# A change to a kernel

A Trainium2 kernel in raw Bass. Each change is traced through the code before it is run; then its result is given, and at the end why.

## The inputs

From the reference program:

~~~python
kernel_name = 'mk_vit_tower_d2_tok_img1024_r4_b76f5e'
~~~

The reference program's inputs, by name, type and shape:

~~~text
x: float32 [64, 3, 96, 96]
L0_tok_W_lin: float32 [256, 768]
L0_tok_b_lin: float32 [256]
L0_tok_class_token: float32 [1, 1, 256]
L0_tok_position_embeddings: float32 [1, 37, 256]
L0_attn_W_up: float32 [256, 256]
L0_attn_b_up: float32 [256]
L0_attn_conv_w: float32 [128, 3]
L0_attn_conv_b: float32 [128]
L0_attn_W_delta: float32 [128, 128]
L0_attn_b_delta: float32 [128]
L0_attn_W_B: float32 [128, 64]
L0_attn_b_B: float32 [64]
L0_attn_W_C: float32 [128, 64]
L0_attn_b_C: float32 [64]
L0_attn_A_log: float32 [128, 64]
L0_attn_D_skip: float32 [128]
L0_attn_W_down: float32 [128, 256]
L0_attn_b_down: float32 [256]
L0_ffn_gate_weight: float32 [8, 256]
L0_ffn_gate_bias: float32 [8]
L0_ffn_up_weights: float32 [8, 128, 256]
L0_ffn_down_weights: float32 [8, 256, 128]
L0_ffn_shared_up_weight: float32 [512, 256]
L0_ffn_shared_down_weight: float32 [256, 512]
L1_attn_W_dq: float32 [256, 64]
L1_attn_W_uq: float32 [64, 256]
L1_attn_W_dkv: float32 [256, 64]
L1_attn_W_uk: float32 [64, 256]
L1_attn_W_uv: float32 [64, 256]
L1_attn_W_o: float32 [256, 256]
L1_ffn_Wr: float32 [256, 8]
L1_ffn_br: float32 [8]
L1_ffn_W1: float32 [8, 256, 512]
L1_ffn_b1: float32 [8, 512]
L1_ffn_W2: float32 [8, 512, 256]
L1_ffn_b2: float32 [8, 256]
~~~

## The kernel

This version passes the check below. Parts that the changes do not touch are left out, as marked.

~~~python
from contextlib import ExitStack
import concourse.bass as bass
from concourse import mybir
P = 128
NI, L = 64, 37
NP = L - 1
T = NI * L
IC = 8
CH = IC * L
NCH = NI // IC
D, HALVES = 256, 2
FK = 6
# ... lines 13 to 50 left out
ds = bass.ds
# ... lines 52 to 56 left out
         ("before", P), ("not_first", E8 * TT), ("tile_ends", TT), ("one8", E8), ("slot_tile", ST),
# ... lines 58 to 78 left out
def build(nc, small, dense, patches, w_lin, a_rows, up0, dn0, w1, w2, b1, b2, gates_dram, slots,
          rows_dram, delta_dram, h_dram, gate_dram, out):
    with ExitStack() as ctx:
        def sb(name, shape, dt=F32):
            return ctx.enter_context(nc.sbuf_tensor(name, shape, dt))
        def sem(name):
            return ctx.enter_context(nc.semaphore(name))
        RING = SLOTS * STEP
        REST = 16608
        mem = sb("mem", [P, RING + REST])
        AREA = 30720
        def at(off, words, dt=F32):
            v = mem[:, off:off + words]
            return v if dt == F32 else v.bitcast(dt)
        def home(off, words, dt=F32):
            assert off + words <= REST
            return at(RING + off, words, dt)
        hT = home(0, HALVES * T).rearrange("p (a i l) -> p a i l", a=HALVES, i=NI)
        hF = hT.rearrange("p a i l -> p a (i l)")
        hT0 = at(16704, HALVES * T).rearrange("p (a i l) -> p a i l", a=HALVES, i=NI)
        hF0 = hT0.rearrange("p a i l -> p a (i l)")
        xn = home(4736, HALVES * TP).rearrange("p (a t) -> p a t", a=HALVES)
        gflat = home(9600, 2 * E8 * CH)
# ... lines 102 to 107 stand in the diff
        posb = sb("posb", [P, HALVES, L])
        lg = sb("lg", [P, TT, E8])
        sc = sb("sc", [P, TT, E8])
        rt1 = sb("rt1", [P, TT, E8])
        rt2 = sb("rt2", [P, TT, E8])
        rt2b = sb("rt2b", [P, TT, E8])
        pairs = sb("pairs", [P, TT, 2, 6])
        gsum = sb("gsum", [P, TT, 2])
        gsel = sb("gsel", [P, TT, 2])
        red = sb("red", [P, TT])
        area = mem[:, 0:AREA]
        a_off = [0]
        def carve(words, dt=F32):
            v = area[:, a_off[0]:a_off[0] + words]
            a_off[0] += words
            assert a_off[0] <= AREA, a_off[0]
            return v if dt == F32 else v.bitcast(dt)
# ... lines 125 to 146 left out
        a_stat = home(0, 4096, BF16).rearrange("p (g e n) -> p g e n", g=P // 8, e=4)
        delta_in = [home(4096 + n * 1024, 1024, BF16).rearrange("p (g t) -> p g t", g=P // 8) for n in range(2)]
        dx_in = [home(6144 + n * 1280, 1024, BF16).rearrange("p (m x n) -> p m x n", m=GROUPS, x=4)
                 for n in range(INJ)]
        b_in = [home(6144 + n * 1280 + 1024, 256, BF16).rearrange("p (m n) -> p m n", m=GROUPS)
                for n in range(INJ)]
        yF = home(9984, T)
        y3 = yF.rearrange("p (i l) -> p i l", i=NI)
        c_win = home(12352, SLOTS * 256)
        c_win4 = c_win.rearrange("p (s j w) -> p s j w", s=2 * SLOTS, j=4)
        c_all = home(14400, PAIRS * L).rearrange("p (q l) -> p q l", q=PAIRS)
        y_rows = [home(15584 + n * 512, 512) for n in range(2)]
# ... lines 159 to 210 left out
        ps = ctx.enter_context(nc.psum_tensor("ps", [P, 8, 512], F32))
        def S(name):
            o, w = AT[name]
            return sm[:, o:o + w]
        def W(name):
            o, w = WAT[name]
            return wd[:, o:o + w]
        ident = S("ident")
        w_up = W("w_up").rearrange("p (k n) -> p k n", k=2)
        gate_w = W("gate_w").rearrange("p (k n) -> p k n", k=2)
        w_r = W("w_r").rearrange("p (k n) -> p k n", k=2)
        w_dqkv = W("w_dqkv").rearrange("p (k n) -> p k n", k=2)
        w_u = W("w_u")
        w_o = W("w_o").rearrange("p (k n) -> p k n", k=2)
        small_in, dense_in, patches_first = sem("small_in"), sem("dense_in"), sem("patches_first")
        lin_in = [sem("lin_in0"), sem("lin_in1")]
        patches_in = [sem("patches_in0"), sem("patches_in1")]
        ffn0_in, ffn1_in = sem("ffn0_in"), sem("ffn1_in")
# ... lines 229 to 235 stand in the diff
        zc_ps, z_copied, c_copied = sem("zc_ps"), sem("z_copied"), sem("c_copied")
        soft_step, delta_ready, dx_ready = sem("soft_step"), sem("delta_ready"), sem("dx_ready")
        right_ready, soft_abs = sem("right_ready"), sem("soft_abs")
        a_in, a_exp, a_step, a_ready = sem("a_in"), sem("a_exp"), sem("a_step"), sem("a_ready")
        b_ps, b_biased, b_split = sem("b_ps"), sem("b_biased"), sem("b_split")
        dx_ps, piece_copied, piece_cut = sem("dx_ps"), sem("piece_copied"), sem("piece_cut")
        h_out, gate_out, kept_back = sem("h_out"), sem("gate_out"), sem("kept_back")
        zeros_set = sem("zeros_set")
        delta_out, factors_out = sem("delta_out"), sem("factors_out")
        delta_loaded = [sem("delta_loaded0"), sem("delta_loaded1")]
        inject_in = [sem(f"inject_in{n}") for n in range(INJ)]
        decay_ps, decayed = sem("decay_ps"), sem("decayed")
        injected, multed, added = sem("injected"), sem("multed"), sem("added")
        window, read_ps = sem("window"), sem("read_ps")
        y_evicted, y_turned, y_copied = sem("y_evicted"), sem("y_turned"), sem("y_copied")
        y_added, y_gated = sem("y_added"), sem("y_gated")
        down_ps, scan_h = sem("down_ps"), sem("scan_h")
# ... lines 253 to 281 left out
        wo_ps, attn_h = sem("wo_ps"), sem("attn_h")
# ... lines 283 to 293 left out
                    step(NCH - 2 + cj, cj, p, False, cj == 0)
            last()
        def ahead(c, cj, p, d):
            return (c, cj, p + d) if p + d < 4 else (c + 1, 1 - cj, p + d - 4)
        def tile(i, u):
            return i * 4 + (u + 2), u % 2, (u + 2) % 4
        def half(i, u):
            return i * 2 + (u + 2) // 2
        def quarter(i, u):
            return i + (u + 2) // 4
        def slot_tiles(eng, step):
            for u in range(-2, 4):
                step(0, u)
            with eng.Fori(1, ST // 4 - 1) as i:
                for u in range(4):
                    step(i, u)
            for u in range(4):
# ... lines 311 to 329 stand in the diff
            nc.scalar.activation(sq[:, j, :, :], xn[:, :, ds(c * CH, CH)],
                                 ACT.Square).then_inc(LN["squared"], 1)
        def act_rstd(act, s, c, j, bank):
            act.wait_ge(LN["var"], LN_FROM[s] + c + 1)
            act.wait_ge(LN["normed"], LN_FROM[s] + c + 1)
            nc.scalar.activation(rstd[:, j, :], ps[:, bank, 0:CH], ACT.Ln,
                                 bias=S("eps")).then_inc(LN["logvar"], 1)
            act.wait_ge(LN["logvar"], LN_FROM[s] + c + 3)
            nc.scalar.activation(rstd[:, j, :], rstd[:, j, :], ACT.Exp,
                                 scale=-0.5).then_inc(LN["rstd"], 1)
        def dve_center(dve, s, c, bank):
            h = hF0 if s == "scan" else hF
            dve.wait_ge(LN["mean"], LN_FROM[s] + c + 1)
# ... lines 343 to 348 stand in the diff
            nc.vector.tensor_tensor(xn[:, :, ds(c * CH, CH)], xn[:, :, ds(c * CH, CH)],
                                    bc(rstd[:, j, :], 1, HALVES),
                                    ALU.mult).then_inc(LN["normed"], 1)
        def staged(eng, step, lag):
            first = lag + lag % 2
            for k in range(first):
                step(k, k % 2, lambda d: k >= d)
            with eng.Fori(first // 2, NCH // 2) as i:
                for j in range(2):
                    step(i * 2 + j, j, lambda d: True)
            for k in range(NCH, NCH + lag):
                step(k, k % 2, lambda d: k - d < NCH)
        def logit_cols(c):
            return ds(c * CH, CH + (TP - T if isinstance(c, int) and c == NCH - 1 else 0))
        def pe_logits(pe, s, ln, c, bank, w):
            cols = logit_cols(c)
            n = CH + (TP - T if isinstance(c, int) and c == NCH - 1 else 0)
            pe.wait_ge(LN["normed"], LN_FROM[ln] + c + 3)
            if not (isinstance(c, int) and c == 0):
                pe.wait_ge(s["logits_copied"], c)
            for k in range(HALVES):
                mm = nc.tensor.matmul(ps[0:E8, bank, 0:n], w[:, k, :], xn[:, k, cols],
                                      start=(k == 0), stop=(k == HALVES - 1))
            mm.then_inc(s["logits"], 1)
        def act_logits(act, s, c, bank):
            cols = logit_cols(c)
            n = CH + (TP - T if isinstance(c, int) and c == NCH - 1 else 0)
            act.wait_ge(s["logits"], c + 1)
            nc.scalar.activation(cwT[:, cols], ps[0:E8, bank, 0:n],
# ... lines 378 to 404 left out
        def piece(c, j, nt):
            if isinstance(c, int) and c < 2:
# ... lines 407 to 409 left out
        def pieces(c, nt):
            return E8 if isinstance(c, int) and c < 2 else nt
        def pe_up(w, row0, cols, bank):
            for k in range(HALVES):
                mm = nc.tensor.matmul(ps[:, bank, 0:CH], w[:, k, row0:row0 + P], xn[:, k, cols],
                                      start=(k == 0), stop=(k == HALVES - 1))
            return mm
        def pe_shared(pe, s, up_w, dn_w):
            for g in range(2 * 4 + 2):
                if g < 8:
                    if g >= 3:
                        pe.wait_ge(s["shared_relu"], g - 2)
                    pe_up(up_w, (E8 + g % 4) * P, ds(g // 4 * CH, CH),
                          5 + g % 3).then_inc(s["shared_up"], 1)
                if g >= 2:
                    g -= 2
                    pe.wait_ge(s["shared_hid"], g + 1)
                    for m in range(HALVES):
                        nc.tensor.matmul(ps[:, 1 + 2 * (g // 4) + m, 0:CH],
                                         dn_w[:, E8 + g % 4, m * P:(m + 1) * P], hid2[:, g % 3, :],
                                         start=(g % 4 == 0), stop=False, skip_group_check=True)
        def act_shared(act, s):
            for g in range(8):
                act.wait_ge(s["shared_up"], g + 1)
                nc.scalar.activation(hid[:, g % 3, :], ps[:, 5 + g % 3, 0:CH],
                                     ACT.Relu).then_inc(s["shared_relu"], 1)
                act.wait_ge(s["shared_relu"], g + 1)
                nc.scalar.activation(hid2[:, g % 3, :], hid[:, g % 3, :],
                                     ACT.Square).then_inc(s["shared_hid"], 1)
        def pe_moe(pe, s, ln, nt, up_w, dn_w):
# ... lines 440 to 446 stand in the diff
                if not on(0):
                    return
                n = pieces(c, nt)
# ... lines 450 to 456 stand in the diff
                        pe.wait_ge(s["relu"], g + 1)
                        pe_up(up_w, j * P, ds(c * CH, CH), 5 + b).then_inc(s["up"], 1)
                    if j == 0:
                        pe.wait_ge(s["h"], c + 1)
                    if j >= 2:
                        g, b = piece(c, j - 2, nt)
                        pe.wait_ge(s["hid"], g + 4)
                        for m in range(HALVES):
                            mm = nc.tensor.matmul(ps[:, 1 + 2 * cj + m, 0:CH],
                                                  dn_w[:, j - 2, m * P:(m + 1) * P], hid2[:, b, :],
                                                  start=(j == 2 and n == nt), stop=(j == n + 1),
                                                  skip_group_check=True)
                mm.then_inc(s["down"], 1)
            staged(pe, step, 1)
            return norm_mean
        def act_exp(act, ready, done, sign):
            act.wait_ge(ready, 1)
# ... lines 474 to 478 left out
                    return
                n = pieces(c, nt)
                for j in range(n):
                    g, b = piece(c, j, nt)
                    act.wait_ge(s["up"], g + 1)
                    act.wait_ge(s["hid"], g + 1)
                    nc.scalar.activation(hid[:, b, :], ps[:, 5 + b, 0:CH],
                                         ACT.Relu).then_inc(s["relu"], 1)
                    if on(1) and j == 6:
                        act_square(act, ln, c - 1, 1 - cj)
                if on(1):
                    act_rstd(act, ln, c - 1, 1 - cj, 0)
            staged(act, step, 1)
        def dve_moe(dve, s, ln, nt):
            dve.sem_inc(s["hid"], 3)
            dve.sem_inc(s["h"], 2)
# ... lines 495 to 500 stand in the diff
                start = isinstance(c, int) and c == 0
                if start:
                    dve.wait_ge(s["gates_first"], 16)
                else:
                    dve.wait_ge(gates_in, (c - cj) * 8 + 16)
                for j in range(pieces(c, nt)):
                    if start and j == EF:
                        dve.wait_ge(gates_in, 16)
                    g, b = piece(c, j, nt)
                    dve.wait_ge(s["relu"], g + 4)
                    a = hid[:, b, :]
                    if j < E8:
                        nc.vector.tensor_tensor(hid3[:, b, :], a, gbc[:, cj, j, :],
                                                ALU.mult).then_inc(s["gate1"], 1)
                        dve.wait_ge(s["gate1"], c * E8 + j + 1)
                        factor = hid3[:, b, :]
                    else:
                        factor = a
# ... lines 519 to 530 stand in the diff
                sp.dma_start(gbc[:, cj, experts, :],
                             gates_dram[experts, ds(c * CH, CH)].partition_broadcast(P)
                             ).then_inc(done or s["gates_in0" if cj == 0 else "gates_in1"], 16)
            sp.wait_ge(s["cwT_first"], 1)
            sp.dma_start(gates_dram[:, 0:512], cwT[:, 0:512]).then_inc(s["gates_out"], 16)
            sp.wait_ge(s["gates_out"], 16)
            load_gates(0, 0, slice(0, EF), s["gates_first"])
            load_gates(0, 0, slice(EF, E8))
            sp.wait_ge(s["cwT"], 4)
            sp.dma_start(gates_dram[:, 512:T], cwT[:, 512:T]).then_inc(s["gates_out"], 16)
            sp.wait_ge(s["gates_out"], 32)
            load_gates(1, 1)
            with sp.Fori(1, NCH // 2) as i:
                for cj in range(2):
                    c = i * 2 + cj
                    sp.wait_ge(s["h"], c + 1)
                    load_gates(c, cj)
# ... lines 548 to 571 left out
        def _(sp):
# ... lines 573 to 577 left out
            def load_patches(c, j):
                if not isinstance(c, int):
                    sp.wait_ge(embedded, c * 2 + 2)
                sp.dma_start(xin[:, j, :, :], patches[ds(c, 1), :, :, :].rearrange(
# ... lines 582 to 591 left out
            sp.wait_ge(embedded, 4 + 2 * NCH)
            sp.dma_start(h_dram, hF0).then_inc(h_out, 16)
# ... lines 594 to 662 left out
            sp.dma_start(hF, h_dram).then_inc(kept_back, 16)
# ... lines 664 to 674 left out
            sp.wait_ge(scan_h, NCH + 2)
# ... lines 676 to 678 left out
            sp.wait_ge(attn_h, NCH)
# ... lines 680 to 684 left out
            def load_rows(i, u, first=False):
# ... lines 686 to 688 left out
                sp.dma_start(slot_row[r], slots[ds(s * P, P), :]).then_inc(slots_in[r], 16)
# ... lines 690 to 697 left out
        def _(pool):
            nc.gpsimd.memset(ones[:], 1.0 / D).then_inc(consts_set, 1)
# ... lines 700 to 719 left out
            nc.gpsimd.tensor_tensor(a_term, a_part[0], a_part[1], ALU.add).then_inc(a_step, 1)
            pool.wait_ge(a_step, 9)
            nc.gpsimd.tensor_tensor(a_term, a_term, a_part[2], ALU.add).then_inc(a_step, 1)
# ... lines 723 to 732 left out
            pool.wait_ge(LN["normed"], LN_FROM["scan"] + NCH + 2)
# ... lines 734 to 797 left out
        def _(pe):
            ln = "scan"
            def pe_embed(k, j, on):
# ... lines 801 to 803 left out
                            pe.wait_ge(lin_in[0], 16)
                            pe.wait_ge(patches_first, 16)
                        if start and f == FK // 2:
                            pe.wait_ge(lin_in[1], 16)
                            pe.wait_ge(patches_in[0], 16)
                        mm = nc.tensor.matmul(ps[:, 2 * j + m, 0:IC * NP],
                                              wl[:, f, m * P:(m + 1) * P], xin[:, j, f, :],
                                              start=(f == 0), stop=(f == FK - 1))
                    return mm
                if on(0):
                    start = isinstance(k, int) and k == 0
                    if not start:
                        pe.wait_ge(patches_in[j], (k - j) * 8 + 16)
                    if not isinstance(k, int):
                        pe.wait_ge(embedded, k * 2 + 2)
                    products(0, start)
                if isinstance(k, int) and k == 1:
# ... lines 821 to 827 stand in the diff
                if on(2):
                    c = k - 2
                    pe.wait_ge(dense_in, 16)
                    pe.wait_ge(LN["normed"], LN_FROM[ln] + c + 3)
                    pe.wait_ge(up_right, c + 1)
                    for m in range(2):
                        for f in range(HALVES):
                            mm = nc.tensor.matmul(ps[:, 6 + m, 0:CH], w_up[:, f, m * P:(m + 1) * P],
                                                  xn[:, f, ds(c * CH, CH)],
                                                  start=(f == 0), stop=(f == 1))
                    mm.then_inc(up_ps, 1)
                if on(1):
                    pe_var(pe, ln, k - 1, 1 - j, 5)
            staged(pe, pe_embed, 2)
            pe.wait_ge(embedded, 4 + 2 * NCH)
            w_b, w_c = W("w_bc")[:, 0:N], W("w_bc")[:, N:2 * N]
            for c in range(NCH):
# ... lines 845 to 854 left out
            pe.wait_ge(LN["normed"], LN_FROM["scan"] + NCH + 2)
# ... lines 856 to 932 left out
                    if t < L:
                        for b, k in quads_made(t, m):
                            if k == 0:
                                pe.wait_ge(delta_loaded[b % 2], 16 * (b // 2 + 1))
                            make_quad(b, k)
            turn_y(NYB - 1)
            ln = "moe0"
            def pe_down(k, j, on):
                if on(0):
                    pe.wait_ge(scan_h, k + 1)
                    pe.wait_ge(y_gated, k + 1)
                    if isinstance(k, int) and k == 0:
                        pe.wait_ge(kept_back, 16 * 4)
                    for m in range(2):
                        mm = nc.tensor.matmul(ps[:, 2 + 2 * j + m, 0:CH],
                                              W("w_down")[:, m * P:(m + 1) * P],
# ... lines 949 to 955 stand in the diff
                if on(3):
                    pe_logits(pe, MOE["moe0"], ln, k - 3, 1, gate_w)
            pe.wait_ge(zeros_set, 5)
            staged(pe, pe_down, 3)
            pe_turn_logits(pe, MOE["moe0"])
            pe.wait_ge(ffn0_in, 32)
            pe_shared(pe, MOE["moe0"], up0s, dn0s)
            pe_turn_weights(pe, MOE["moe0"], 1, rt1)
            last_mean = pe_moe(pe, MOE["moe0"], "attn", 12, up0s, dn0s)
            before_ln = "attn"
            pe.sem_inc(scores_ps, 2)
            pe.sem_inc(p_turned, 2)
            pe.sem_inc(o_ps, 2)
            pe.sem_inc(o_turned, 2)
            pe.sem_inc(wo_ps, 2)
            def compress(c):
                if isinstance(c, int) and c in (1, 2):
                    pe.wait_ge(k_copied, c)
                elif not isinstance(c, int) or c > 2:
                    pe.wait_ge(attn_h, c - 2)
                if not isinstance(c, int) or c > 3:
                    pe.wait_ge(MOE["moe1"]["logits_copied"], c - 3)
                pe.wait_ge(LN["normed"], LN_FROM[before_ln] + c + 3)
                for k in range(HALVES):
                    mm = nc.tensor.matmul(ps[:, 6, 0:CH], w_dqkv[:, k, :], xn[:, k, ds(c * CH, CH)],
                                          start=(k == 0), stop=(k == 1))
                mm.then_inc(cc_ps, 1)
            def queries(c):
                pe.wait_ge(cc_copied, c + 1)
                if not (isinstance(c, int) and c < 3):
                    pe.wait_ge(LN["logvar"], LN_FROM[ln] + c)
# ... lines 987 to 996 left out
            def scores(c, cj, p):
                k = c * 4 + p
                if isinstance(k, int) and k == 0:
                    pe.wait_ge(LN["logvar"], LN_FROM[before_ln] + NCH + 2)
# ... lines 1001 to 1039 left out
            def pe_step(c, cj, p, more2, more1):
# ... lines 1041 to 1055 left out
                    values(*ahead(c, cj, p, 1))
                pe.wait_ge(p_copied, k + 2)
                pe.wait_ge(v_spread, k + 2)
                pe.wait_ge(o_copied, k + 1)
                for im in range(2):
                    nq = 64 if im == 0 else L
                    for ab in range(2 * KG):
                        mm = nc.tensor.matmul(ps[64 * im:64 * im + nq, 5, ab * VB:(ab + 1) * VB],
                                              probT[0:KG * L, ab // KG, ab % KG, 64 * im:64 * im + nq],
                                              vm[p % 2][0:KG * L, im, ab, :], start=True, stop=True)
                mm.then_inc(o_ps, 1)
                if more1 or p < 2:
                    scores(*ahead(c, cj, p, 2))
                if p == 1 and not (isinstance(c, int) and c == 0):
                    if more1:
                        pe.wait_ge(k_copied, c + 2)
                    else:
# ... lines 1073 to 1079 stand in the diff
                if p == 3 and not (isinstance(c, int) and c == 0):
                    pe_var(pe, ln, c - 1, 1 - cj, 7)
                pe.wait_ge(o_scaled, k + 1)
                for a in range(2):
                    mm = nc.tensor.transpose(ps[:, 5, O_T + a * QR:O_T + (a + 1) * QR],
                                             osb[p % 2][0:QR, a, :, :].rearrange("p h d -> p (h d)"),
                                             ident[0:QR, 0:QR])
                mm.then_inc(o_turned, 1)
                if more2 and p == 3:
                    compress(c + 2)
            def pe_last():
# ... lines 1091 to 1097 stand in the diff
                pe_logits(pe, MOE["moe1"], ln, NCH - 1, 6, w_r)
            ln = "moe1"
            attention(pe, pe_first, pe_step, pe_last)
            pe_turn_logits(pe, MOE["moe1"])
            def turn_rows(t):
                n = min(P, T - t * P)
                if t >= 2:
                    pe.wait_ge(rows_copied, t - 1)
                for k in range(HALVES):
                    nc.tensor.transpose(ps[0:n, 3 + t % 2, k * P:(k + 1) * P],
                                        hF[:, k, t * P:t * P + n], ident)
                for k in range(HALVES):
                    mm = nc.tensor.transpose(ps[0:n, 3 + t % 2, D + k * P:D + (k + 1) * P],
                                             xn[:, k, t * P:t * P + n], ident)
                mm.then_inc(rows_ps, 1)
            for t in range(4):
                turn_rows(t)
            pe.wait_ge(chosen, 1)
            onehot = rt1[:].rearrange("p t e -> p (t e)")
            nc.tensor.matmul(ps[:, 1, 0:TT * E8], S("before"), onehot, start=True, stop=True)
            nc.tensor.matmul(ps[:, 2, 0:TT * E8], ones[:], onehot, start=True,
# ... lines 1119 to 1129 left out
            def expert_of(s):
                return pe.value_load(expert_i[0:1, ds(s, 1)], min_val=0, max_val=E8 - 1)
            def hidden(s, j, e):
                pe.wait_ge(x_copied, s + 3)
                pe.wait_ge(hid_biased, s + 1)
                for k in range(2):
                    mm = nc.tensor.matmul(ps[:, 2 + j, 0:HID1], slot_xT[j][:, k, :],
                                          w1s[:, k, ds(e * HID1, HID1)], start=(k == 0), stop=(k == 1))
# ... lines 1138 to 1145 left out
            def outputs(s, j, e):
                pe.wait_ge(hid_copied, s + 3)
                pe.wait_ge(y_biased, s + 1)
                for k in range(4):
                    mm = nc.tensor.matmul(ps[:, 6 + j, 0:D], hid_rT[j][:, k, :],
                                          w2s[:, ds(e * 4 + k, 1), :].rearrange("p o d -> p (o d)"),
# ... lines 1152 to 1154 left out
            def pe_tile(i, u, last=False):
                s, j, r = tile(i, u)
                first = isinstance(i, int) and i == 0 and u == -2
# ... lines 1158 to 1179 left out
        def _(act):
            act.wait_ge(small_in, 16)
            ln = "scan"
            nc.scalar.preload_act_table_set("natural_log_exp_and_others")
            act.sem_inc(LN["logvar"], 2)
# ... lines 1185 to 1188 left out
            def act_embed(k, j, on):
                if on(1):
                    act_square(act, ln, k - 1, 1 - j)
                if on(2):
                    c = k - 2
                    act.wait_ge(up_ps, c + 1)
                    nc.scalar.activation(leftp[:, ds(c * IC, IC), 2:L + 2],
                                         ps[:, 6, 0:CH].rearrange("p (i l) -> p i l", i=IC),
                                         ACT.Identity, bias=S("b_up")[:, 0:1]).then_inc(up_left, 1)
                    nc.scalar.activation(sright[:, ds(c * CH, CH)], ps[:, 7, 0:CH], ACT.Identity,
# ... lines 1199 to 1203 left out
            def act_silu(k, j, on):
# ... lines 1205 to 1208 left out
                if on(1):
                    c = k - 1
                    act.wait_ge(zc_ps, c + 1)
                    nc.scalar.activation(dz[:, ds(c * CH, CH)], ps[:, 1 - j, 0:CH], ACT.Identity,
# ... lines 1213 to 1218 left out
                if on(0):
                    nc.scalar.activation(sright[:, ds(k * CH, CH)], sright[:, ds(k * CH, CH)],
# ... lines 1221 to 1224 left out
            act.wait_ge(LN["normed"], LN_FROM["scan"] + NCH + 2)
# ... lines 1226 to 1335 left out
            def act_step(c, cj, p, more2, more1):
# ... lines 1337 to 1355 left out
                if p == 3 and not (isinstance(c, int) and c == 0):
                    act_rstd(act, ln, c - 1, 1 - cj, 7)
                if p == 2 and not (isinstance(c, int) and c == 0):
                    act_square(act, ln, c - 1, 1 - cj)
                if p == 2 and not (isinstance(c, int) and c < 2):
# ... lines 1361 to 1407 left out
        def _(dve):
# ... lines 1409 to 1415 left out
            for m in range(HALVES):
                pos = S("pos").rearrange("p (a l) -> p a l", a=2)[:, m, :]
                nc.vector.tensor_scalar(posb[:, m, 1:L], pos[:, 1:L], S("b_lin")[:, m:m + 1], None,
                                        ALU.add).then_inc(pos_ready, 1)
                nc.vector.tensor_tensor(posb[:, m, 0:1], pos[:, 0:1], S("cls")[:, m:m + 1],
                                        ALU.add).then_inc(pos_ready, 1)
            dve.wait_ge(pos_ready, 4)
            for m in range(HALVES):
                nc.vector.tensor_copy(hT0[:, m, :, 0], posb[:, m, 0:1].broadcast_to([P, NI])
                                      ).then_inc(pos_ready, 1)
            dve.sem_inc(embedded, 4)
            ln = "scan"
            dve.sem_inc(LN["centered"], 2)
            dve.sem_inc(LN["normed"], 2)
            w = S("conv_w")
            def dve_embed(k, j, on):
                if on(1):
                    dve_center(dve, ln, k - 1, 4)
                if on(0):
                    dve.wait_ge(embedded_ps, k + 1)
                    for m in range(HALVES):
# ... lines 1437 to 1443 stand in the diff
                    images = ds(c * IC, IC)
                    dve.wait_ge(up_left, c + 1)
                    nc.vector.tensor_scalar(cv[:, images, :], leftp[:, images, 0:L], w[:, 0:1],
                                            S("conv_b"), ALU.mult, ALU.add).then_inc(conv_step, 1)
                    for s_ in (1, 2):
                        dve.wait_ge(conv_step, c * 3 + s_)
                        nc.vector.scalar_tensor_tensor(out=cv[:, images, :], in0=leftp[:, images, s_:L + s_],
                                                       scalar=w[:, s_:s_ + 1], in1=cv[:, images, :],
                                                       op0=ALU.mult, op1=ALU.add).then_inc(conv_step, 1)
            staged(dve, dve_embed, 2)
            for q in range(NQ):
                qs = slice(q * QT, (q + 1) * QT)
                dve.wait_ge(z_copied, (q + 1) * NCH // NQ + 2)
                nc.vector.scalar_tensor_tensor(out=delta[:, qs], in0=dz[:, qs], scalar=-1.0,
                                               in1=dz[:, qs], op0=ALU.mult,
                                               op1=ALU.min).then_inc(soft_abs, 1)
            dve.wait_ge(x_ready, NCH)
            for k in range(3):
                n = min(8, THALF - 8 * k)
                dve.wait_ge(b_ps, k + 1)
                for i in range(2):
                    got = ps[:, 4 + k, 0:n * N].rearrange("p (t n) -> p t n", t=n)
                    rest = b_rest[:, 8 * k:8 * k + n, i * N:(i + 1) * N]
                    nc.vector.scalar_tensor_tensor(out=rest, in0=got, scalar=S("own_half")[:, i:i + 1],
                                                   in1=bc(S("b_b")[:, i * N:(i + 1) * N], 1, n),
                                                   op0=ALU.mult, op1=ALU.add).then_inc(b_biased, 1)
            for q in range(NQ):
                qs = slice(q * QT, (q + 1) * QT)
                dve.wait_ge(soft_step, 2 * q + 2)
                nc.vector.scalar_tensor_tensor(out=delta[:, qs], in0=dz[:, qs], scalar=0.0,
                                               in1=delta[:, qs], op0=ALU.max,
                                               op1=ALU.add).then_inc(delta_ready, 1)
# ... lines 1476 to 1506 left out
            def add_injected(t, m):
# ... lines 1508 to 1513 left out
                else:
                    dve.wait_ge(multed, u - GROUPS + 1)
                    nc.vector.tensor_tensor(now, now, got, ALU.add).then_inc(added, 1)
            for u in range(GROUPS * L):
                v = u + 1
                if GROUPS <= v < GROUPS * L:
                    decay_state(v // GROUPS, v % GROUPS)
                add_injected(u // GROUPS, u % GROUPS)
            dve.wait_ge(kept_back, 16 * 4)
            dve.wait_ge(y_copied, NYB)
            for c in range(NCH):
                cs = slice(c * CH, (c + 1) * CH)
                y = images(yF, c * IC, IC)
                nc.vector.scalar_tensor_tensor(out=y, in0=paired(xs1, c * IC, IC), scalar=S("d_skip"),
                                               in1=y, op0=ALU.mult, op1=ALU.add).then_inc(y_added, 1)
                dve.wait_ge(y_added, c + 1)
                nc.vector.tensor_tensor(gated[:, cs], yF[:, cs], sright1[:, cs],
                                        ALU.mult).then_inc(y_gated, 1)
# ... lines 1532 to 1537 stand in the diff
                    for m in range(2):
                        mm = nc.vector.scalar_tensor_tensor(
                            out=hF[:, m, cs], in0=ps[:, 2 + 2 * j + m, 0:CH],
                            scalar=S("b_down")[:, m:m + 1], in1=hF[:, m, cs], op0=ALU.add, op1=ALU.add)
# ... lines 1542 to 1547 stand in the diff
            s = MOE["moe0"]
            dve.wait_ge(s["logits_turned"], 1)
            lgp = ps[:, 0, 0:TT * E8].rearrange("p (t e) -> p t e", t=TT)
            nc.vector.tensor_copy(lg[:], lgp).then_inc(s["lg"], 1)
            dve.wait_ge(s["exp"], 1)
            link(nc.vector.tensor_scalar(sc[:], sc[:], 1.0, None, ALU.add))
            link(nc.vector.reciprocal(sc[:], sc[:]))
            link(nc.vector.tensor_tensor(rt2[:], sc[:], bc(S("gate_b"), 1, TT), ALU.add))
            g4 = rt2[:].rearrange("p t (g e) -> p t g e", g=2)
            link(nc.vector.tensor_tensor(pairs[:, :, :, 0:3], g4[:, :, :, 0:3], g4[:, :, :, 1:4], ALU.add))
            link(nc.vector.tensor_tensor(pairs[:, :, :, 3:5], g4[:, :, :, 0:2], g4[:, :, :, 2:4], ALU.add))
            link(nc.vector.tensor_tensor(pairs[:, :, :, 5:6], g4[:, :, :, 0:1], g4[:, :, :, 3:4], ALU.add))
            link(nc.vector.tensor_reduce(gsum[:], pairs[:], AX, ALU.max))
            link(nc.vector.tensor_tensor(gsel[:, :, 0:1], gsum[:, :, 0:1], gsum[:, :, 1:2], ALU.is_ge))
            link(nc.vector.tensor_scalar(gsel[:, :, 1:2], gsel[:, :, 0:1], -1.0, 1.0, ALU.mult, ALU.add))
            link(nc.vector.tensor_tensor(g4, g4, bc(gsel[:], 3, 4), ALU.mult))
            dve_first_max(link, rt2[:], lg[:], rt1[:])
            link(nc.vector.scalar_tensor_tensor(out=rt2[:], in0=rt1[:], scalar=-1e30, in1=rt2[:],
                                                op0=ALU.mult, op1=ALU.add))
            dve_first_max(link, rt2[:], lg[:], rt2b[:])
            link(nc.vector.tensor_tensor(rt1[:], rt1[:], rt2b[:], ALU.add))
            link(nc.vector.tensor_tensor(rt1[:], rt1[:], sc[:], ALU.mult))
            link(nc.vector.tensor_reduce(red[:], rt1[:], AX, ALU.add))
            link(nc.vector.tensor_scalar(red[:], red[:], 1e-20, None, ALU.add))
# ... lines 1572 to 1584 left out
            def soften(c, cj, p):
# ... lines 1586 to 1589 left out
                nc.vector.tensor_tensor(pr.rearrange("p (a h) l -> p a h l", a=2),
                                        ps[0:QR, 0:2, 0:8 * L].rearrange("p a (h l) -> p a h l", h=8),
                                        bc(bc(S("causal")[0:QR], 1, 8), 1, 2),
                                        ALU.add).then_inc(masked, 1)
# ... lines 1594 to 1610 left out
            def scale_outputs(c, cj, p):
                k = c * 4 + p
                dve.wait_ge(o_ps, k + 3)
                o = ps[0:QR, 5, 0:2 * KG * VB].rearrange("p (x d) -> p x d", x=2 * KG)
                nc.vector.reciprocal(rows[0:QR], o[:, :, KG * DK:VB]).then_inc(inverted, 1)
                dve.wait_ge(inverted, k + 1)
                dve.wait_ge(o_turned, k + 1)
                o = o[:, :, 0:KG * DK].rearrange("p (a b) (h d) -> p a b h d", a=2, h=KG)
                inv = rows[0:QR].rearrange("p (a b) h -> p a b h", a=2)
                for b in range(KG):
                    h0 = min(KG * b, 8 - KG)
                    skip = KG * b - h0
                    ins = nc.vector.tensor_tensor(osb[p % 2][0:QR, :, KG * b:h0 + KG, :],
                                                  o[:, :, b, skip:KG, :],
                                                  bc(inv[:, :, b, skip:KG], 3, DK), ALU.mult)
                ins.then_inc(o_scaled, 1)
            def add_projected(c):
# ... lines 1628 to 1637 stand in the diff
                if more1 or p < 3:
                    spread_values(*ahead(c, cj, p, 1))
                if p == 1 and not (isinstance(c, int) and c == 0):
                    add_projected(c - 1)
                if p == 2 and not (isinstance(c, int) and c == 0):
                    dve_center(dve, ln, c - 1, 7)
                if p == 0 and not (isinstance(c, int) and c < 2):
                    dve_scale(dve, ln, c - 2, cj)
            def dve_last():
# ... lines 1647 to 1652 stand in the diff
            dve.wait_ge(MOE["moe1"]["logits_turned"], 1)
            link(nc.vector.tensor_tensor(lg[:], lgp, bc(S("b_r"), 1, TT), ALU.add))
            dve_first_max(link, lg[:], rt2[:], rt1[:])
            nc.vector.tensor_tensor(rt1[:], rt1[:], bc(S("real"), 2, E8), ALU.mult).then_inc(chosen, 1)
            link(nc.vector.tensor_reduce(red[:], lg[:], AX, ALU.max))
            nc.vector.tensor_tensor(lg[:], lg[:], bc(red[:], 2, E8), ALU.subtract).then_inc(lg1, 1)
            dve.wait_ge(exp1, 1)
            link(nc.vector.tensor_reduce(red[:], sc[:], AX, ALU.add))
            link(nc.vector.reciprocal(red[:], red[:]))
            link(nc.vector.tensor_tensor(sc[:], sc[:], bc(red[:], 2, E8), ALU.mult))
            dve.wait_ge(chosen, 1)
            link(nc.vector.tensor_tensor(rt2[:], rt1[:], sc[:], ALU.mult))
            link(nc.vector.tensor_reduce(gate[:], rt2[:], AX, ALU.add))
            dve.wait_ge(counted, 1)
            totF, runF = tot[:].rearrange("p e t -> p (e t)"), run[:].rearrange("p e t -> p (e t)")
            link(nc.vector.tensor_scalar(tot[:], ps[:, 2, 0:TT * E8].rearrange("p (t e) -> p e t", t=TT),
                                         float(D), None, ALU.mult))
            link(nc.vector.tensor_tensor_scan(runF, S("not_first"), totF, 0.0, ALU.mult, ALU.add))
# ... lines 1671 to 1673 left out
            link(nc.vector.tensor_reduce(ntile[:, 0, :], full, AX, ALU.add))
            link(nc.vector.tensor_tensor_scan(ntile[:, 1, :], S("one8"), ntile[:, 0, :], 0.0, ALU.mult,
                                              ALU.add))
# ... lines 1677 to 1679 left out
            link(nc.vector.tensor_tensor(run[:], run[:], bc(ntile[:, 2, :], 2, TT), ALU.add))
            link(nc.vector.tensor_tensor(rt2[:], run[:].rearrange("p e t -> p t e"),
                                         ps[:, 1, 0:TT * E8].rearrange("p (t e) -> p t e", t=TT), ALU.add))
            link(nc.vector.tensor_tensor(rt2[:], rt2[:], rt1[:], ALU.mult))
            link(nc.vector.tensor_reduce(slot_f[:], rt2[:], AX, ALU.add))
# ... lines 1685 to 1693 left out
            link(nc.vector.tensor_reduce(spare2, owner, AX, ALU.add))
# ... lines 1695 to 1706 left out
            def bias_hidden(s, j):
                e = dve.value_load(expert_i[0:1, ds(s, 1)], min_val=0, max_val=E8 - 1)
                dve.wait_ge(hid_ps, s + 3)
                dve.wait_ge(hid_relu, s + 1)
                nc.vector.tensor_tensor(hid_b[j], ps[:, 2 + j, :], b1r[:, ds(e * HID1, HID1)],
                                        ALU.add).then_inc(hid_biased, 1)
            def finish_rows(i, u):
                s, j, r = tile(i, u)
                e = dve.value_load(expert_i[0:1, ds(s, 1)], min_val=0, max_val=E8 - 1)
                dve.wait_ge(y_ps, s + 3)
                if not (isinstance(i, int) and half(i, u) == 0):
                    dve.wait_ge(y_out[j], half(i, u) * 16)
                nc.vector.tensor_tensor(out_row[j], ps[:, 6 + j, 0:D], b2r[:, ds(e * D, D)],
                                        ALU.add).then_inc(y_biased, 1)
                nc.vector.tensor_copy(slot_token[:, ds(s, 1)],
                                      slot_row[r][:, ROW - 1:ROW].bitcast(I32))
                dve.wait_ge(y_biased, s + 3)
                nc.vector.scalar_tensor_tensor(out=out_row[j], in0=out_row[j],
                                               scalar=slot_row[r][:, 2 * D:2 * D + 1],
                                               in1=slot_row[r][:, 0:D], op0=ALU.mult,
                                               op1=ALU.add).then_inc(y_ready, 1)
            def dve_tile(i, u, last=False):
                s, j, r = tile(i, u)
                bias_hidden(s, j)
                if not (isinstance(i, int) and i == 0 and u == -2):
# ... lines 1732 to 1734 left out
def kernel(**inputs):
# ... lines 1736 to 1760 left out
    pieces = {
# ... lines 1762 to 1781 left out
        "one8": every(np.ones(E8)), "slot_tile": every(np.arange(ST)),
# ... lines 1783 to 1816 left out
    h_dram = nc.dram_tensor("h_kept", (P, HALVES, T), F32, kind="Internal").ap()
# ... lines 1818 to 1822 left out
~~~

## The check

Each version is built for the chip and then run in the instruction-level simulator with its race detector on. The run must end, and the outputs must be finite and agree with the reference within bounds. A version can fail by a data race, a semaphore race, a deadlock, NaN or inf, wrong values, a read of memory that it has not written, or a refusal by the build. The simulator fills memory that was never written with NaN and refuses most reads of bytes that still belong to an earlier tile. The race detector takes semaphore waits and drains, with what follows from them, as order. Queue order serves between TensorE's matmuls and transposes, except in the row-tile case below; on another engine it does not order a compute instruction's write after an earlier compute instruction's read, whatever the distance. It also counts as data races, when nothing orders them, two engines on one PSUM bank and 32-partition quadrant, reads included; two matmuls from different row tiles of one tiling mode into one bank and quadrant; and two Pool instructions in which different Q7 cores both read or both write the same 16 partitions, the cores being counted from each operand's start partition. A wait on an engine's compute instruction covers its earlier compute instructions. Most reads of SBUF or PSUM bytes last written under another tensor's name are refused, padding included.

## Change 1, to the kernel above

~~~diff
--- before.py
+++ after.py
@@ -102,6 +102,7 @@
         gbc = gflat.rearrange("p (a e t) -> p a e t", a=2, e=E8)
         sq = home(14336, 2 * HALVES * CH).rearrange("p (j k t) -> p j k t", j=2, k=HALVES)
         rstd = home(15520, 2 * CH).rearrange("p (j t) -> p j t", j=2)
+        hsum = home(16112, CH)
         wd = at(29952, NDENSE)
         sm = sb("sm", [P, NSMALL])
         ones = sb("ones", [P, P])
@@ -229,7 +230,7 @@
         consts_set = sem("consts_set")
         pos_ready = sem("pos_ready")
         embedded_ps, embedded = sem("embedded_ps"), sem("embedded")
-        LN = {n: sem(f"ln_{n}") for n in ("mean", "centered", "squared", "var", "logvar", "rstd", "normed")}
+        LN = {n: sem(f"ln_{n}") for n in ("summed", "mean", "centered", "squared", "folded", "var", "logvar", "rstd", "normed")}
         LN_FROM = {"scan": 0, "moe0": NCH, "attn": 2 * NCH, "moe1": 3 * NCH}
         up_ps, up_left, up_right = sem("up_ps"), sem("up_left"), sem("up_right")
         conv_step, x_ready = sem("conv_step"), sem("x_ready")
@@ -311,19 +312,14 @@
                 step(ST // 4 - 1, u, last=(u == 3))
         block = ctx.enter_context(nc.Block())
         def pe_mean(pe, s, c, bank, deep=1):
-            h = hF0 if s == "scan" else hF
+            pe.wait_ge(LN["summed"], LN_FROM[s] + c + 1)
             pe.wait_ge(LN["centered"], LN_FROM[s] + c + 3 - deep)
-            for k in range(HALVES):
-                mm = nc.tensor.matmul(ps[:, bank, 0:CH], ones[:], h[:, k, ds(c * CH, CH)],
-                                      start=(k == 0), stop=(k == HALVES - 1))
-            mm.then_inc(LN["mean"], 1)
+            nc.tensor.matmul(ps[:, bank, 0:CH], ones[:], hsum, start=True, stop=True).then_inc(LN["mean"], 1)
         def pe_var(pe, s, c, j, bank, deep=1):
-            pe.wait_ge(LN["squared"], LN_FROM[s] + c + 1)
+            pe.wait_ge(LN["folded"], LN_FROM[s] + c + 1)
             pe.wait_ge(LN["logvar"], LN_FROM[s] + c + 3 - deep)
-            for k in range(HALVES):
-                mm = nc.tensor.matmul(ps[:, bank, 0:CH], ones[:], sq[:, j, k, :],
-                                      start=(k == 0), stop=(k == HALVES - 1))
-            mm.then_inc(LN["var"], 1)
+            nc.tensor.matmul(ps[:, bank, 0:CH], ones[:], sq[:, j, 0, :],
+                             start=True, stop=True).then_inc(LN["var"], 1)
         def act_square(act, s, c, j):
             act.wait_ge(LN["centered"], LN_FROM[s] + c + 3)
             act.wait_ge(LN["logvar"], LN_FROM[s] + c + 1)
@@ -343,6 +339,16 @@
             nc.vector.tensor_tensor(xn[:, :, ds(c * CH, CH)], h[:, :, ds(c * CH, CH)],
                                     bc(ps[:, bank, 0:CH], 1, HALVES),
                                     ALU.subtract).then_inc(LN["centered"], 1)
+        def dve_sum(dve, s, c, ready, n):
+            h = hF0 if s == "scan" else hF
+            dve.wait_ge(ready, n)
+            dve.wait_ge(LN["mean"], LN_FROM[s] + c)
+            nc.vector.tensor_tensor(hsum, h[:, 0, ds(c * CH, CH)], h[:, 1, ds(c * CH, CH)],
+                                    ALU.add).then_inc(LN["summed"], 1)
+        def dve_fold(dve, s, c, j):
+            dve.wait_ge(LN["squared"], LN_FROM[s] + c + 1)
+            nc.vector.tensor_tensor(sq[:, j, 0, :], sq[:, j, 0, :], sq[:, j, 1, :],
+                                    ALU.add).then_inc(LN["folded"], 1)
         def dve_scale(dve, s, c, j):
             dve.wait_ge(LN["rstd"], LN_FROM[s] + c + 1)
             dve.wait_ge(LN["centered"], LN_FROM[s] + c + 3)
@@ -440,7 +446,6 @@
             pe.wait_ge(s["cwT"], 4)
             pe.wait_ge(s["cwT_first"], 1)
             def norm_mean(c):
-                pe.wait_ge(s["h"], c + 3)
                 pe.wait_ge(LN["logvar"], LN_FROM[ln] + c + 2)
                 pe_mean(pe, ln, c, 0)
             def step(c, cj, on):
@@ -450,7 +455,7 @@
                 for j in range(n + 2):
                     if on(1) and j == 5:
                         norm_mean(c - 1)
-                    if on(1) and j == 8:
+                    if on(1) and j == 9:
                         pe_var(pe, ln, c - 1, 1 - cj, 0)
                     if j < n:
                         g, b = piece(c, j, nt)
@@ -495,6 +500,7 @@
             def step(c, cj, on):
                 if not on(0):
                     dve_center(dve, ln, c - 1, 0)
+                    dve_fold(dve, ln, c - 1, 1 - cj)
                     dve_scale(dve, ln, c - 1, 1 - cj)
                     return
                 gates_in = s["gates_in0" if cj == 0 else "gates_in1"]
@@ -519,12 +525,15 @@
                     nc.vector.tensor_tensor(hid2[:, b, :], a, factor, ALU.mult).then_inc(s["hid"], 1)
                     if on(1) and j == 5:
                         dve_center(dve, ln, c - 1, 0)
+                    if on(1) and j == 7:
+                        dve_fold(dve, ln, c - 1, 1 - cj)
                 if on(1):
                     dve_scale(dve, ln, c - 1, 1 - cj)
                 dve.wait_ge(s["down"], c + 1)
                 cs = ds(c * CH, CH)
                 nc.vector.tensor_tensor(hF[:, :, cs], hF[:, :, cs], ps[:, 1 + 2 * cj:3 + 2 * cj, 0:CH],
                                         ALU.add).then_inc(s["h"], 1)
+                dve_sum(dve, ln, c, s["h"], c + 3)
             staged(dve, step, 1)
         def sp_gates(sp, s):
             def load_gates(c, cj, experts=slice(0, E8), done=None):
@@ -821,7 +830,6 @@
                     pe.wait_ge(consts_set, 2)
                     pe.wait_ge(pos_ready, 6)
                 if on(1):
-                    pe.wait_ge(embedded, k * 2 + 4)
                     pe_mean(pe, ln, k - 1, 4)
                 if on(0):
                     products(1).then_inc(embedded_ps, 1)
@@ -949,7 +957,6 @@
                                               gated[:, ds(k * CH, CH)], start=True, stop=True)
                     mm.then_inc(down_ps, 1)
                 if on(1):
-                    pe.wait_ge(scan_h, k + 2)
                     pe_mean(pe, ln, k - 1, 0)
                 if on(2):
                     pe_var(pe, ln, k - 2, j, 6 + j, deep=2)
@@ -1073,7 +1080,6 @@
                         pe.wait_ge(attn_h, c - 1)
                     project(c - 1, 1 - cj)
                 if p == 2 and not (isinstance(c, int) and c == 0):
-                    pe.wait_ge(attn_h, c)
                     pe_mean(pe, ln, c - 1, 7)
                 if p == 2 and not (isinstance(c, int) and c < 2):
                     pe_logits(pe, MOE["moe1"], ln, c - 2, 6, w_r)
@@ -1091,7 +1097,6 @@
                 pe.wait_ge(attn_h, NCH - 1)
                 pe.wait_ge(LN["logvar"], LN_FROM[ln] + NCH + 1)
                 project(NCH - 1, 1)
-                pe.wait_ge(attn_h, NCH)
                 pe_mean(pe, ln, NCH - 1, 7)
                 pe_logits(pe, MOE["moe1"], ln, NCH - 2, 6, w_r)
                 pe_var(pe, ln, NCH - 1, 1, 7)
@@ -1437,7 +1442,9 @@
                         nc.vector.tensor_tensor(hT0[:, m, ds(k * IC, IC), 1:L],
                                                 ps[:, 2 * j + m, 0:IC * NP].rearrange("p (i l) -> p i l", i=IC),
                                                 bc(posb[:, m, 1:L], 1, IC), ALU.add).then_inc(embedded, 1)
+                    dve_sum(dve, ln, k, embedded, k * 2 + 6)
                 if on(1):
+                    dve_fold(dve, ln, k - 1, 1 - j)
                     dve_scale(dve, ln, k - 1, 1 - j)
                 if on(2):
                     c = k - 2
@@ -1532,6 +1539,8 @@
             dve.sem_inc(scan_h, 2)
             ln = "moe0"
             def dve_down(k, j, on):
+                if on(2):
+                    dve_fold(dve, ln, k - 2, j)
                 if on(0):
                     cs = ds(k * CH, CH)
                     dve.wait_ge(down_ps, k + 1)
@@ -1542,6 +1551,8 @@
                     mm.then_inc(scan_h, 1)
                 if on(1):
                     dve_center(dve, ln, k - 1, 0)
+                if on(0):
+                    dve_sum(dve, ln, k, scan_h, k + 3)
                 if on(2):
                     dve_scale(dve, ln, k - 2, j)
             staged(dve, dve_down, 3)
@@ -1628,10 +1639,13 @@
                 dve.wait_ge(wo_ps, c + 3)
                 nc.vector.tensor_tensor(hF[:, :, ds(c * CH, CH)], hF[:, :, ds(c * CH, CH)],
                                         ps[:, 6:8, 0:CH], ALU.add).then_inc(attn_h, 1)
+                dve_sum(dve, ln, c, attn_h, c + 1)
             def dve_first():
                 soften(0, 0, 0)
                 spread_values(0, 0, 0)
             def dve_step(c, cj, p, more2, more1):
+                if p == 3 and not (isinstance(c, int) and c == 0):
+                    dve_fold(dve, ln, c - 1, 1 - cj)
                 if more1 or p < 3:
                     soften(*ahead(c, cj, p, 1))
                 scale_outputs(c, cj, p)
@@ -1647,6 +1661,7 @@
                 dve_scale(dve, ln, NCH - 2, 0)
                 add_projected(NCH - 1)
                 dve_center(dve, ln, NCH - 1, 7)
+                dve_fold(dve, ln, NCH - 1, 1)
                 dve_scale(dve, ln, NCH - 1, 1)
             ln = "moe1"
             attention(dve, dve_first, dve_step, dve_last)
~~~

### Trace

1. Hunks in order.
- `hsum = home(16112, CH)`: a new fp32 buffer of 296 words.
- `LN` gains `summed` and `folded`.
- `pe_mean` reads `hsum` in one matmul. `pe_var` reads `sq[:, j, 0, :]` in one matmul and waits on `folded`.
- New `dve_sum` and `dve_fold`.
- `norm_mean` loses its `s["h"]` wait, and the MoE `pe_var` moves from j 8 to j 9.
- `dve_moe` gains a fold (tail, and after j 7) and a sum after the `h` add.
- Waits on `embedded`, `scan_h` and `attn_h` before the means are dropped (four places).
- `dve_embed`, `dve_down`, `add_projected`, `dve_step` and `dve_last` gain sums or folds.

2. Space and aliasing of `hsum`. `rstd` starts at 15520 and holds 592 words, so it ends at 16112. `hsum` covers 16112 to 16408, inside REST = 16608, and the assert in `home` holds. The printed view that overlaps it is `y_rows[1]`, 16096 to 16608, a scan-phase buffer. Could a sum for moe0 hit a pending read of `y_rows`? DVE passes `dve.wait_ge(y_copied, NYB)` before `dve_down`, and those copies follow the turning of the rows. On the way into the scan, the last `hsum` read is mean 7, and the Ln of moe's predecessor, `normed` = NCH + 2, comes later and is waited on by Pool, ACT and PE. Lines 125–146 and 159–210 are left out, so an unprinted view there cannot be checked. All views are of the one tensor `mem`, so no other tensor's name is involved.

3. Operands. `hsum` is a [128, 296] fp32 SBUF view, and the output is 296 fp32 words, under one 512-word bank. `start=True, stop=True` replaces a two-matmul group and so writes fresh values. `ones` holds 1/D; the sum of both halves times 1/D is the same mean, and the folded squares give the same variance. Both DVE inputs start at partition 0, so the Trainium skill's page on VectorE, which warns of two SBUF inputs in different quadrants, is satisfied. The fold writes exactly over its in0, at 1x mode for fp32 two-input work, so nothing is shifted.

4. Single-buffer `hsum`. Sum c waits `mean >= LN_FROM + c`, meaning mean c-1 has completed its read. Mean c waits `summed >= LN_FROM + c + 1`. For scan c = 0 the wait is for 0; for moe0 c = 0 it is for 8, which is all scan means. Write, read and rewrite are all ordered.

5. Square buffers. ACT writes `sq[:, j]` for c after `logvar >= LN_FROM + c + 1`. `logvar` starts at 2, so this is Ln of c-2, which follows var c-2, which waited for `folded` of c-2. Is the fold's own write ordered with PE's read? `pe_var` waits `folded >= c + 1`. The fold waits `squared >= c + 1`. The j arguments agree: embed k-1 uses 1-j, down k-2 uses j, MoE and attention c-1 use 1-cj, and the last uses 1 for chunk 7.

6. Embedding. `embedded` is 4 at first and gains 2 per chunk, so chunk k gives 2k+6, the value in `dve_sum(dve, ln, k, embedded, k * 2 + 6)`. The column 0 copies carry `pos_ready`; that later-instruction wait covers them on DVE. k = 0: sum 0. k = 1: PE mean 0, products, then DVE center 0, embed 1, sum 1 (mean 1 already reached), fold 0, scale 0. k = 4: PE mean 3 needs sum 3, issued in DVE step 3 ahead of fold 2. k = 8: mean 7, center 7, fold 7. Did the removed `embedded, k*2+4` wait guard a bank? Products at k reuse banks last read for k-2, guarded by `embedded, k * 2 + 2`. The dropped wait is implied by `summed`, and bank 4 by `centered`.

7. Down phase. `scan_h` starts at 2; chunk k gives k+3, as the sum waits. At k = 2: PE down 2 (scan_h 3, chunk 0), mean 1 (sum 1, from DVE step 1), var 0 needs fold 0. DVE begins step 2 with fold 0, which needs square 0, which needs center 0 from DVE step 1. There is no loop through PE's later work. Sum 2 waits for mean 1, already needed by center 1. At k = 9, fold 7 comes first and PE var 7 follows. ACT's step order lies in 1226–1335, but fold 0 asks ACT only for a square whose `centered` and `logvar` inputs are already produced.

8. MoE with c = 1, eight pieces, j from 0 to 9. PE at j 5 needs sum 0, which DVE issues at the end of step 0. DVE after j 5 centers; ACT after relu 6 squares; DVE after j 7 folds. Piece 7 needs up 7, issued by PE at j 7, before the var at j 9. Does j 9 exist? `range(n + 2)` is 0..9, so yes. With 12 pieces, var at 9 comes before up 9, and fold needs nothing beyond piece 7. No wait cycle appears.

9. MoE bank 0 and the dropped `h` wait. Var c-1 follows fold, square and center, so DVE's read of the mean is over. Mean c waits Ln of c-1. `h` starts at 2, and sum c waits c+3, so `summed` implies the old wait. For chunk 7 the DVE tail is center, fold, scale; the matching PE calls are in left-out lines around `pe_first`, and ACT's tail is in 1226–1335. Fold 7 adds only a square that the earlier variance needed anyway.

10. Attention. `attn_h` counts one per chunk, so c+1 is right. Step c, p = 1: add and sum c-1, whose mean c-2 PE did in step c-1 at p 2. At p 2: PE mean c-1 into bank 7, after sum, hence after DVE read banks 6 and 7; DVE centers at the end. At p 3 DVE first folds c-1, which needs ACT's p 2 square. Could ACT at p 2 need DVE's p 3? The printed p 2 softening, spreading, `scale_outputs` and centering all precede it on DVE; lines 1337–1355 are not shown. Of DVE, PE's p 3 var needs the fold alone, ahead of `o_scaled`, and DVE's fold stands before `scale_outputs`, so that pair does not lock.

11. Ending. `dve_last`: scale 6 (fold 6 done in step 7, p 3), add 7, sum 7 (mean 6 done), center, fold, scale. PE: project 7, mean 7 on sum 7, logits 6 in bank 6, whose DVE read precedes sum 7, then var 7. The lines close.

12. Weighing. No printed line yields a failure. The riskiest new access is DVE's rewrite of the single `hsum` against PE's read, closed by `dve.wait_ge(LN["mean"], LN_FROM[s] + c)`. Remaining doubt lies in unseen `home` views and ACT's order around p 2. The forecast is a pass.

Verdict before the run: it passes the check (chance of passing: 86 in 100).

### Result

The version passed the check. It also gave the right result on a Trainium2 chip.

## Why change 1 passed

A near version deadlocked:

~~~text
DeadlockException: Deadlock detected!
simulate(): machine quiescent with 21 timeline(s) still parked — deadlock:
  Core 0: DVE waits for ACT, ACT waits for PE, PE waits for DVE.
  The program has branches, so an instruction said to be still to come may never run.
  Core 0: DVE is stuck at I-10302 (EventSemaphore, just before kernel.py:355): ln_rstd (Sem120) is 16 and must be >= 17. ACT I-8217 (Activation, kernel.py:334) would add 1, but comes 2 instructions after I-8214, where ACT is stuck; 9 more instructions would add to it.
[cut]
~~~

From that version to this one:

~~~diff
--- before.py
+++ after.py
@@ -456,5 +456,5 @@
                     if on(1) and j == 5:
                         norm_mean(c - 1)
-                    if on(1) and j == 10:
+                    if on(1) and j == 9:
                         pe_var(pe, ln, c - 1, 1 - cj, 0)
                     if j < n:
~~~

The fragile place is where `pe_moe` issues the previous chunk's variance. `staged` with lag 1 unrolls steps 0 and 1 with Python integers, so `pieces(c, nt)` returns E8 there. E8 is 8: `g4` splits it into two groups of four. The loop `for j in range(n + 2)` then runs j from 0 to 9. `if on(1) and j == 9:` is reached on the last trip. By then PE has issued up 7 at j 7, and DVE's fold, placed after piece 7, needs no later PE work.

The near version had `j == 10`. At c = 1 that branch is never emitted, so the variance of chunk 0 is missing. For "attn", `LN_FROM` is 16. DVE's `dve_scale` at the end of step 1 needs `ln_rstd` 17 and the message shows it holding 16. ACT is stuck shortly before the Exp that would add 1, likely at `act.wait_ge(LN["var"], LN_FROM[s] + c + 1)`. PE waits for DVE, likely on a `hid` wait in step 2; the cut message does not name it.

The deciding rule comes from the code: a fixed index inside an unrolled loop at which an instruction is issued that every pass needs must occur at the loop's shortest trip count. The new `hsum` is kept right by `dve.wait_ge(LN["mean"], LN_FROM[s] + c)`. The chip run also gave the right result.

The trace in hindsight. Step 8 decided it: it asked "Does j 9 exist?" and answered "`range(n + 2)` is 0..9", the boundary that the near version crossed. Recounted: eight pieces at c = 1, twelve from c = 2 on, fold after piece 7, up 7 at j 7. The semaphore counts hold too: 2k+6 for `embedded`, k+3 for `scan_h`, c+3 for `h`, c+1 for `attn_h`. Steps 2, 7, 9 and 10 leaned on left-out lines; step 2 also could not place `hsum` against `wd = at(29952, NDENSE)`, since the value of RING is not printed. The pass settles those doubts for the checker. Step 12 named `hsum` as the riskiest access; the near run's failure lay in step 8's lines.

To carry over. When an instruction is moved to another fixed index inside an unrolled loop whose trip count varies, check that the index occurs at the shortest trip count, and that what it waits for needs nothing issued later on the same engine.
